# A change to a kernel

A Trainium2 kernel in raw Bass. Each change is traced through the code before it is run; then its result is given, and at the end why.

## The inputs

The reference program's inputs, by name, type and shape:

~~~text
r_dense_features: float32 [512, 128]
ids: int32 [512, 26]
tbl_0: float32 [1000, 128]
tbl_1: float32 [12500, 128]
tbl_2: float32 [1000, 128]
tbl_3: float32 [12500, 128]
tbl_4: float32 [1000, 128]
tbl_5: float32 [1250, 128]
tbl_6: float32 [12500, 128]
tbl_7: float32 [12500, 128]
tbl_8: float32 [125000, 128]
tbl_9: float32 [12500, 128]
tbl_10: float32 [12500, 128]
tbl_11: float32 [12500, 128]
tbl_12: float32 [1250, 128]
tbl_13: float32 [1000, 128]
tbl_14: float32 [1250, 128]
tbl_15: float32 [12500, 128]
tbl_16: float32 [1000, 128]
tbl_17: float32 [1000, 128]
tbl_18: float32 [12500, 128]
tbl_19: float32 [1250, 128]
tbl_20: float32 [1000, 128]
tbl_21: float32 [1000, 128]
tbl_22: float32 [1000, 128]
tbl_23: float32 [1000, 128]
tbl_24: float32 [1000, 128]
tbl_25: float32 [1000, 128]
W_top1: float32 [607, 512]
b_top1: float32 [512]
W_top2: float32 [512, 256]
b_top2: float32 [256]
W_top3: float32 [256, 1]
~~~

## The kernel

This version passes the check below.

~~~python
from contextlib import ExitStack
import concourse.bass as bass
from concourse import mybir
B = 512
D = 128
VOCAB = [1000, 12500, 1000, 12500, 1000, 1250, 12500, 12500, 125000, 12500, 12500, 12500, 1250, 1000,
         1250, 12500, 1000, 1000, 12500, 1250, 1000, 1000, 1000, 1000, 1000, 1000]
NT = len(VOCAB)
F = NT + 1
P = 128
T = B // P
QS = 32
SLOTS = P // 4
H1, H2 = 512, 256
N1, N2 = H1 // P, H2 // P
WARM = 4, 6
HOT_FROM = [0, 0, 0, 0, 0, 0, 0, 2, 2, 2, 2]
HOT = len(HOT_FROM)
EARLY = HOT_FROM.count(0)
HOT_ROWS = min(VOCAB)
HR = 8
HP = HOT_ROWS // HR
HALVES = [slice(0, HR // 2), slice(HR // 2, HR)]
HA = HP // 16 * 16
STEPS = 3 * HR
RAWS = 3
LANDED = 32
SPREAD = [2, 4, 7, HOT]
HOT_TABLES = [i for i in range(NT) if VOCAB[i] == HOT_ROWS][:HOT]
TABLES = HOT_TABLES + [i for i in range(NT) if i not in HOT_TABLES]
FEATURES = [0] + [1 + i for i in TABLES]
FIRST_GATHERED = [sum(t >= start for start in HOT_FROM) for t in range(T)]
ROW0 = [sum(NT - FIRST_GATHERED[u] for u in range(t)) - FIRST_GATHERED[t] for t in range(T)]
ROWS = sum(NT - first for first in FIRST_GATHERED)
GROUPS = [[range(a, min(a + 4, NT)) for a in range(first, NT, 4)] for first in FIRST_GATHERED]
SHIFTS = (F - 1) // 2
ZROWS = F + SHIFTS
PAIRS = F * SHIFTS
PC = 3
KP = PAIRS // PC
PF = F // PC
GRAM_PARTS = 8
PART = SLOTS // GRAM_PARTS
WHOLE = [(0, F, 0), (F, ZROWS, 0)]
SECOND_END = 2 * PF + SHIFTS
PIECES = [(0, PF, 0), (PF + 1, F, PF + 1), (F, SECOND_END, 0), (SECOND_END, ZROWS, SECOND_END - F)]
PIECES_READ = [1, 3, 4]
KEEP_WARM = 4
AFTER_HOT = [[], [("group", 0, 0)], [("group", 0, 1)], [("dense",)], [("group", 0, 2)], [("group", 0, 3)], [("group", 0, 4)]]
ITEMS = []
for _i in range(EARLY):
    ITEMS += [("hot", _i)] + AFTER_HOT[_i]
ITEMS += [("group", 1, 0), ("group", 1, 1), ("group", 1, 2), ("hot", 7), ("group", 1, 3), ("group", 1, 4)]
ITEMS += [("hot", 8), ("group", 2, 0), ("group", 2, 1), ("hot", 9), ("hot", 10), ("group", 2, 2), ("group", 2, 3)]
ITEMS += [("group", 3, 0), ("group", 3, 1), ("group", 3, 2), ("group", 3, 3)]
BANKS, _turned = [], 0
for _item in ITEMS:
    BANKS.append((2 + _item[1] % 2 if _item[1] <= EARLY else 2) if _item[0] == "hot" else _turned % 2)
    _turned += _item[0] != "hot"
BY_VECTOR = [("group", 3, 1)]
EYE, B1 = 0, P
PACKED = B1 + N1
def by_vector(item):
    return item in BY_VECTOR
def hot_columns(i):
    return slice(HOT_FROM[i] * P, B)
def copies(n, vector):
    return sum(by_vector(x) == vector for x in ITEMS[: n + 1])
def hot_done(i):
    return ITEMS.index(("hot", i)) + 1
def zs_done(t, c):
    if t < T - 1:
        return len(WHOLE) * (t + 1)
    return len(WHOLE) * t + PIECES_READ[c]
def pair_rows():
    rows = []
    for f in range(F):
        for k in range(1, SHIFTS + 1):
            lo, hi = sorted((FEATURES[f], FEATURES[(f + k) % F]))
            rows.append(D + lo * F - lo * (lo + 1) // 2 + hi - lo - 1)
    return rows
def build(nc, dense, ids, hot_ids, hot_rows, tables, w1, w2, b2, w3, packed, out, ids_half):
    fp32, bf16, fp16, i32 = mybir.dt.float32, mybir.dt.bfloat16, mybir.dt.float16, mybir.dt.int32
    ALU = mybir.AluOpType
    ACT = mybir.ActivationFunctionType
    with ExitStack() as ctx:
        def sb(name, shape, dt=fp32):
            return ctx.enter_context(nc.sbuf_tensor(name, shape, dt))
        def pb(name, shape):
            return ctx.enter_context(nc.psum_tensor(name, shape, fp32))
        def sem(name):
            return ctx.enter_context(nc.semaphore(name))
        def top(x):
            return x.bitcast(bf16)[..., 1::2]
        idx = sb("idx", [P, T, NT], i32)
        dense_rows = sb("dense_rows", [P, T, D])
        rows = sb("rows", [P, ROWS, D])
        xt = sb("xt", [D, T, P, F])
        xd = sb("xd", [D, T, P])
        small = sb("small", [P, PACKED])
        eye = small[:, EYE : EYE + P]
        b1s = small[:, B1 : B1 + N1]
        hot_row = sb("hot_row", [HP, HR])
        ids_first = sb("ids_first", [1, 2 * B], i32)
        ids16_first = sb("ids16_first", [1, 2 * B], fp16)
        ones16 = sb("ones16", [1, P], fp16)
        ids_rows = sb("ids_rows", [HOT - 2, B], i32)
        ids16 = sb("ids16", [HOT - 2, B], fp16)
        idb = sb("idb", [P, HOT, B], fp16)
        raw = [sb(f"raw{i}", [HP, HR, D]) for i in range(RAWS)]
        rest = [sb(f"rest{i}", [HP, HR, D]) for i in range(2)]
        low = [sb(f"low{i}", [HP, HR, D], bf16) for i in range(2)]
        onehot = [sb(f"onehot{i}", [HP, HR, B], bf16) for i in range(2)]
        idle = sb("idle", [P, 512], bf16)
        zs = sb("zs", [P, ZROWS * QS])
        flat = sb("flat", [P, PAIRS])
        pairs = sb("pairs", [KP, PC, P])
        w1s = sb("w1s", [P, 2 + PC, H1])
        w1d = sb("w1d", [P, H1])
        w2s = sb("w2s", [P, N1, H2])
        ones = sb("ones", [1, P], bf16)
        b2s = sb("b2s", [1, H2])
        b2_rest = sb("b2_rest", [1, H2])
        b2_low = sb("b2_low", [1, H2], bf16)
        w3s = sb("w3s", [P, H2])
        h1 = sb("h1", [P, N1, P])
        weighted = sb("weighted", [P, H2])
        ysq = sb("ysq", [P, T, QS])
        yt = sb("yt", [P, T, QS])
        p_tr = [pb(f"p_tr{i}", [P, 512]) for i in range(2)]
        p_gram = pb("p_gram", [P, SLOTS * QS])
        p_pair = pb("p_pair", [P, 512])
        p_hot = pb("p_hot", [P, 512])
        p_h1 = pb("p_h1", [P, 512])
        p_h2 = pb("p_h2", [P, 512])
        p_items = p_tr + [p_hot, p_h1]
        p_last_pairs = [p_pair, p_tr[0], p_tr[1]]
        s_ids = sem("s_ids")
        s_hot_row = sem("s_hot_row")
        s_ids_first = sem("s_ids_first")
        s_ids16_first = sem("s_ids16_first")
        s_ids_rows = sem("s_ids_rows")
        s_ids16 = sem("s_ids16")
        s_ids_half = sem("s_ids_half")
        s_idb = [sem(f"s_idb{i}") for i in range(len(SPREAD) - 1)]
        s_bcast = sem("s_bcast")
        s_idb_first = sem("s_idb_first")
        s_idb_second = sem("s_idb_second")
        s_dense = sem("s_dense")
        s_small = sem("s_small")
        s_w1d_in = sem("s_w1d_in")
        s_w1p = sem("s_w1p")
        s_w2 = sem("s_w2")
        s_w3 = sem("s_w3")
        s_b2 = sem("s_b2")
        s_b2_rest = sem("s_b2_rest")
        s_b2_parts = sem("s_b2_parts")
        s_first_raw = [sem(f"s_first_raw{h}") for h in range(2)]
        s_raw = [sem(f"s_raw{i}") for i in range(RAWS)]
        s_rows = [[sem(f"s_rows{t}_{g}") for g in range(len(GROUPS[t]))] for t in range(T)]
        s_idle = sem("s_idle")
        s_ones = sem("s_ones")
        s_clear = sem("s_clear")
        s_w1d = sem("s_w1d")
        s_rest = sem("s_rest")
        s_low = sem("s_low")
        s_onehot = sem("s_onehot")
        s_tr = sem("s_tr")
        s_act = sem("s_act")
        s_dve = sem("s_dve")
        s_gram = sem("s_gram")
        s_zs = sem("s_zs")
        s_flat = sem("s_flat")
        s_pt = sem("s_pt")
        s_pairs = sem("s_pairs")
        s_pairs_dve = sem("s_pairs_dve")
        s_l1 = sem("s_l1")
        s_h1 = sem("s_h1")
        s_h1_dve = sem("s_h1_dve")
        s_l2 = sem("s_l2")
        s_sum = sem("s_sum")
        s_y = sem("s_y")
        s_out = sem("s_out")
        block = ctx.enter_context(nc.Block())
        def raw_landed(i):
            return s_raw[i % RAWS], LANDED * (i // RAWS + (i % RAWS != 0))
        @block.sync
        def _(sp):
            def load_hot(i):
                table = tables[HOT_TABLES[i]].rearrange("(p k) d -> p k d", k=HR)
                for part in (slice(0, HA), slice(HA, HP)):
                    sp.dma_start(raw[i % RAWS][part, :, :], table[part, :, :]).then_inc(s_raw[i % RAWS], 16)
            def spread_ids(n):
                a, b = SPREAD[n : n + 2]
                rows_of = bass.AP(ids_half.tensor, ids_half.offset + (a - 2) * B, [[0, P], [B, b - a], [1, B]])
                sp.dma_start(idb[:, a:b, :], rows_of).then_inc(s_idb[n], 16)
            sp.dma_start(idx[:, :, :], ids.rearrange("(t p) f -> p t f", p=P)).then_inc(s_ids, 16)
            first = tables[HOT_TABLES[0]].rearrange("(p k) d -> p k d", k=HR)
            for h, half in enumerate(HALVES):
                for part in (slice(0, HA), slice(HA, HP)):
                    sp.dma_start(raw[0][part, half, :], first[part, half, :]).then_inc(s_first_raw[h], 16)
            sp.wait_ge(s_ids16, 1)
            sp.dma_start(ids_half, ids16[:, :]).then_inc(s_ids_half, 16)
            load_hot(1)
            sp.wait_ge(s_ids_half, 16)
            spread_ids(0)
            load_hot(2)
            sp.dma_start(dense_rows[:, :, :], dense.rearrange("(t p) d -> p t d", p=P)).then_inc(s_dense, 16)
            spread_ids(1)
            w1_pairs = w1[2 * D :, :].rearrange("(c p) n -> p c n", p=KP)
            w2_rows = w2.rearrange("(k p) n -> p k n", p=P)
            for i in range(RAWS, HOT):
                sp.wait_ge(s_tr, hot_done(i - RAWS))
                load_hot(i)
                if i == RAWS:
                    sp.dma_start(w1s[:, 0:2, :], w1[0 : 2 * D, :].rearrange("(k p) n -> p k n", p=D)).then_inc(s_w1d_in, 16)
                    spread_ids(2)
                elif i <= RAWS + PC:
                    c = i - RAWS - 1
                    sp.dma_start(w1s[0:KP, 2 + c, :], w1_pairs[:, c, :]).then_inc(s_w1p, 16)
                elif i == RAWS + PC + 1:
                    sp.dma_start(w2s[:, :, :], w2_rows).then_inc(s_w2, 16)
            for t in range(T):
                sp.wait_ge(s_y, t + 1)
                sp.dma_start(out[t * P : (t + 1) * P, :].rearrange("(q s) o -> q (s o)", s=QS), yt[0:P:QS, t, :]).then_inc(s_out, 16)
            sp.wait_ge(s_out, 16 * T)
        @block.gpsimd
        def _(pool):
            pool.wait_ge(s_ids, 16)
            for t in range(T):
                for g, group in enumerate(GROUPS[t]):
                    for j in group:
                        pool.indirect_dma_start(
                            rows[:, ROW0[t] + j, :], None, tables[TABLES[j]],
                            bass.IndirectOffsetOnAxis(ap=idx[:, t, j : j + 1], axis=0),
                        ).then_inc(s_rows[t][g], 16)
        def copy_out(copy, n):
            kind, *which = ITEMS[n]
            bank = p_items[BANKS[n]]
            if kind == "group":
                t, g = which
                size, f = len(GROUPS[t][g]), 1 + GROUPS[t][g][0]
                dst = xt[:, t, :, f : f + size].rearrange("d b f -> d f b")
                return copy(dst, bank[:, 0 : size * P].rearrange("d (f b) -> d f b", f=size))
            f, t0 = (1 + which[0], HOT_FROM[which[0]]) if which else (0, 0)
            return copy(xt[:, t0:, :, f], bank[:, t0 * P :].rearrange("d (t b) -> d t b", b=P))
        @block.scalar
        def _(act):
            act.dma_start(ids_first[:, :], hot_ids[0:2, :].rearrange("(o a) b -> o (a b)", o=1)).then_inc(s_ids_first, 16)
            act.dma_start(hot_row[:, :], hot_rows).then_inc(s_hot_row, 16)
            act.dma_start(ids_rows[:, :], hot_ids[2:, :]).then_inc(s_ids_rows, 16)
            act.dma_start(small[:, :], packed).then_inc(s_small, 16)
            act.dma_start(b2s[:, :], b2).then_inc(s_b2, 16)
            act.dma_start(w3s[:, :], w3.to_broadcast([P, H2])).then_inc(s_w3, 16)
            act.wait_ge(s_bcast, 2)
            nc.scalar.copy(idb[0:HP, 1, :], p_tr[1][0:HP, :]).then_inc(s_idb_second, 1)
            def copy_here(*item):
                n = ITEMS.index(item)
                act.wait_ge(s_tr, n + 1)
                if item == ("dense",):
                    nc.scalar.copy(xd[:, :, :], p_items[BANKS[n]][:, :].rearrange("d (t b) -> d t b", b=P))
                copy_out(nc.scalar.copy, n).then_inc(s_act, 1)
            def pick(t, c, end):
                z = zs[:, :]
                shift = 1 if t == T - 1 and c == 0 else QS
                z = bass.AP(z.tensor, z.offset + shift + c * PF * (QS + 1), [z.ap[0], [QS + 1, (end - c) * PF], [shift, SHIFTS]])
                act.wait_ge(s_zs, zs_done(t, end - 1))
                if t:
                    act.wait_ge(s_pt, t)
                once = flat[:, c * KP : end * KP].rearrange("p (f k) -> p f k", k=SHIFTS)
                nc.scalar.copy(once, z).then_inc(s_flat, 1)
            def pairs_out(t):
                act.wait_ge(s_pt, t + 1)
                if t:
                    act.wait_ge(s_l1, t)
                for a, b in ((0, 1), (1, PC)):
                    turned = p_pair[0:KP, a * P : b * P].rearrange("p (c b) -> p c b", b=P)
                    nc.scalar.copy(pairs[:, a:b, :], turned).then_inc(s_pairs, 1)
            def relu(t, outputs):
                act.wait_ge(s_l1, t + 1)
                if t:
                    act.wait_ge(s_l2, t)
                for n in outputs:
                    nc.scalar.activation(h1[:, n, :], p_h1[:, n * P : (n + 1) * P], ACT.Relu,
                                         bias=b1s[:, n : n + 1]).then_inc(s_h1, 1)
            for i in range(EARLY):
                copy_here("hot", i)
                for item in AFTER_HOT[i]:
                    copy_here(*item)
            act.wait_ge(s_small, 16)
            copy_here("group", 1, 0)
            copy_here("group", 1, 1)
            copy_here("group", 1, 2)
            copy_here("hot", 7)
            pick(0, 0, PC)
            pairs_out(0)
            copy_here("group", 1, 3)
            copy_here("group", 1, 4)
            relu(0, range(N1))
            copy_here("hot", 8)
            copy_here("group", 2, 0)
            copy_here("group", 2, 1)
            copy_here("hot", 9)
            pick(1, 0, PC)
            copy_here("hot", 10)
            pairs_out(1)
            copy_here("group", 2, 2)
            copy_here("group", 2, 3)
            relu(1, range(N1))
            copy_here("group", 3, 0)
            pick(2, 0, PC)
            pairs_out(2)
            relu(2, range(N1))
            copy_here("group", 3, 2)
            copy_here("group", 3, 3)
            def last_pairs_out(c):
                act.wait_ge(s_pt, T + c)
                nc.scalar.copy(pairs[:, c, :], p_last_pairs[c][0:KP, 0:P]).then_inc(s_pairs, 1)
            pick(T - 1, 0, 1)
            act.wait_ge(s_l1, T - 1)
            last_pairs_out(0)
            pick(T - 1, 1, 2)
            pick(T - 1, 2, 3)
            last_pairs_out(2)
            relu(T - 1, range(N1 // 2))
        @block.vector
        def _(dve):
            nc.vector.memset(idle[:, :], 0.0).then_inc(s_idle, 1)
            nc.vector.memset(ones16[:, :], 1.0)
            dve.wait_ge(s_ids_first, 16)
            nc.vector.tensor_copy(ids16_first[:, :], ids_first[:, :]).then_inc(s_ids16_first, 1)
            dve.wait_ge(s_ids_rows, 16)
            nc.vector.tensor_copy(ids16[:, :], ids_rows[:, :]).then_inc(s_ids16, 1)
            nc.vector.memset(ones[:, :], 1.0).then_inc(s_ones, 1)
            nc.vector.memset(ysq[:, :, :], 0.0)
            dve.wait_ge(s_bcast, 1)
            nc.vector.tensor_copy(idb[0:HP, 0, :], p_tr[0][0:HP, :]).then_inc(s_idb_first, 1)
            dve.wait_ge(s_hot_row, 16)
            def compare(i):
                if i == 0:
                    dve.wait_ge(s_idb_first, 1)
                elif i == 1:
                    dve.wait_ge(s_idb_second, 1)
                else:
                    dve.wait_ge(s_idb[sum(i >= start for start in SPREAD) - 1], 16)
                if i >= 2:
                    dve.wait_ge(s_tr, hot_done(i - 2))
                cols = hot_columns(i)
                for k in range(HR):
                    nc.vector.tensor_scalar(onehot[i % 2][:, k, cols], idb[0:HP, i, cols], hot_row[:, k : k + 1], None,
                                            ALU.is_equal).then_inc(s_onehot, 1)
            def split(i):
                if i:
                    dve.wait_ge(*raw_landed(i))
                for h, half in enumerate(HALVES):
                    if i == 0:
                        dve.wait_ge(s_first_raw[h], LANDED)
                    words = raw[i % RAWS][:, half, :]
                    nc.vector.tensor_sub(rest[i % 2][:, half, :], words, top(words)).then_inc(s_rest, 1)
                for h, half in enumerate(HALVES):
                    dve.wait_ge(s_rest, 2 * i + h + 1)
                    words = rest[i % 2][:, half, :]
                    nc.vector.tensor_sub(low[i % 2][:, half, :], words, top(words)).then_inc(s_low, 1)
            def turn_gram(t):
                z = zs[:, :].rearrange("p (g f) -> p g f", f=QS)
                gram = p_gram[:, :].rearrange("p (s g) -> p g s", g=QS)
                dve.wait_ge(s_gram, t + 1)
                if t:
                    dve.wait_ge(s_flat, t)
                for a, b, g in WHOLE if t < T - 1 else PIECES:
                    nc.vector.transpose(z[:, a:b, :], gram[:, g : g + b - a, :]).then_inc(s_zs, 1)
            def copy_here(*item):
                n = ITEMS.index(item)
                dve.wait_ge(s_tr, n + 1)
                copy_out(nc.vector.tensor_copy, n).then_inc(s_dve, 1)
            def results_out(t):
                if t == 0:
                    dve.wait_ge(s_w3, 16)
                dve.wait_ge(s_l2, t + 1)
                nc.vector.scalar_tensor_tensor(weighted[:, :], p_h2[:, 0:H2], 0.0, w3s[:, :], ALU.max, ALU.mult,
                                               accum_out=ysq[:, t, 0:1]).then_inc(s_sum, 1)
                dve.wait_ge(s_sum, t + 1)
                nc.vector.transpose(yt[:, t, :], ysq[:, t, :]).then_inc(s_y, 1)
            for i in range(EARLY + 2):
                if i == 3:
                    dve.wait_ge(s_b2, 16)
                    nc.vector.tensor_sub(b2_rest[:, :], b2s[:, :], top(b2s[:, :])).then_inc(s_b2_rest, 1)
                    dve.wait_ge(s_b2_rest, 1)
                    nc.vector.tensor_sub(b2_low[:, :], b2_rest[:, :], top(b2_rest[:, :])).then_inc(s_b2_parts, 1)
                if i == 4:
                    nc.vector.memset(p_gram[:, :], 0.0).then_inc(s_clear, 1)
                if i == 6:
                    dve.wait_ge(s_w1d_in, 16)
                    nc.vector.tensor_add(w1d[:, :], w1s[:, 0, :], w1s[:, 1, :]).then_inc(s_w1d, 1)
                compare(i)
                split(i)
            turn_gram(0)
            compare(9)
            split(9)
            compare(10)
            split(10)
            results_out(0)
            turn_gram(1)
            results_out(1)
            turn_gram(2)
            copy_here("group", 3, 1)
            results_out(2)
            turn_gram(3)
            dve.wait_ge(s_pt, T + 1)
            dve.wait_ge(s_l1, T - 1)
            nc.vector.tensor_copy(pairs[:, 1, :], p_last_pairs[1][0:KP, 0:P]).then_inc(s_pairs_dve, 1)
            dve.wait_ge(s_l1, T + 1)
            dve.wait_ge(s_l2, T - 1)
            for n in range(N1 // 2, N1):
                nc.vector.tensor_scalar(h1[:, n, :], p_hot[:, (n - 2) * P : (n - 1) * P], b1s[:, n : n + 1], 0.0,
                                        ALU.add, ALU.max).then_inc(s_h1_dve, 1)
            results_out(T - 1)
        @block.tensor
        def _(pe):
            order = []
            def through(last, *item):
                order.append(item)
                assert ITEMS[len(order) - 1] == item
                last.then_inc(s_tr, 1)
            def bank_free(n):
                if BANKS[n] in BANKS[:n]:
                    last = max(m for m in range(n) if BANKS[m] == BANKS[n])
                    vector = by_vector(ITEMS[last])
                    pe.wait_ge(s_dve if vector else s_act, copies(last, vector))
            def features_copied(t):
                n = max(n for n, x in enumerate(ITEMS) if x[0] == "group" and x[1] == t or x[0] == "hot" and HOT_FROM[x[1]] <= t)
                pe.wait_ge(s_act, copies(n, False))
                if copies(n, True):
                    pe.wait_ge(s_dve, copies(n, True))
            def select(i, a=0, b=STEPS):
                n = ITEMS.index(("hot", i))
                cols = hot_columns(i)
                if a == 0:
                    bank_free(n)
                    if i:
                        pe.wait_ge(*raw_landed(i))
                for step in range(a, b):
                    j, k = divmod(step, HR)
                    h = k // (HR // 2)
                    if j == 0 and i < EARLY:
                        pe.wait_ge(s_onehot, HR * i + k + 1)
                    elif step == 0:
                        pe.wait_ge(s_onehot, HR * (i + 1))
                    if k % (HR // 2) == 0:
                        if j == 0 and i == 0:
                            pe.wait_ge(s_first_raw[h], LANDED)
                        elif j == 1:
                            pe.wait_ge(s_rest, 2 * i + h + 1)
                        elif j == 2:
                            pe.wait_ge(s_low, 2 * i + h + 1)
                    part = top(raw[i % RAWS][:, k, :]) if j == 0 else top(rest[i % 2][:, k, :]) if j == 1 else low[i % 2][:, k, :]
                    last = nc.tensor.matmul(p_items[BANKS[n]][:, cols], part, onehot[i % 2][:, k, cols],
                                            start=step == 0, stop=step == STEPS - 1)
                if b == STEPS:
                    through(last, "hot", i)
            def turn_dense():
                n = ITEMS.index(("dense",))
                bank_free(n)
                pe.wait_ge(s_dense, 16)
                for t in range(T):
                    last = nc.tensor.transpose(p_items[BANKS[n]][:, t * P : (t + 1) * P], dense_rows[:, t, :], eye)
                through(last, "dense")
            def turn_group(t, g):
                n = ITEMS.index(("group", t, g))
                if (t, g) == (0, 0):
                    pe.wait_ge(s_idb_first, 1)
                elif (t, g) == (0, 1):
                    pe.wait_ge(s_idb_second, 1)
                bank_free(n)
                pe.wait_ge(s_rows[t][g], 16 * len(GROUPS[t][g]))
                for m, j in enumerate(GROUPS[t][g]):
                    last = nc.tensor.transpose(p_items[BANKS[n]][:, m * P : (m + 1) * P], rows[:, ROW0[t] + j, :], eye)
                through(last, "group", t, g)
            def gram(t, part):
                if part == 0:
                    features_copied(t)
                    if t:
                        pe.wait_ge(s_zs, zs_done(t - 1, PC - 1))
                    else:
                        pe.wait_ge(s_clear, 1)
                for s in range(part * PART, (part + 1) * PART):
                    for q in range(4):
                        x = xt[:, t, q * SLOTS + s, :]
                        last = nc.tensor.matmul(p_gram[q * QS : q * QS + F, s * QS : s * QS + F], x, x, start=True, stop=True)
                if part == GRAM_PARTS - 1:
                    last.then_inc(s_gram, 1)
            def layer1_bank(t, n):
                if t == T - 1 and n >= N1 // 2:
                    return p_hot[:, (n - 2) * P : (n - 1) * P]
                return p_h1[:, n * P : (n + 1) * P]
            def layer1_dense(t, outputs=range(N1)):
                for n in outputs:
                    if n == 0:
                        if t:
                            pe.wait_ge(s_h1, N1 * t)
                        else:
                            pe.wait_ge(s_w1d, 1)
                            pe.wait_ge(s_act, copies(ITEMS.index(("hot", EARLY)), False))
                    nc.tensor.matmul(layer1_bank(t, n), w1d[:, n * P : (n + 1) * P], xd[:, t, :],
                                     start=n == 0 or t == T - 1 and n == N1 // 2, stop=False, skip_group_check=True)
            def turn_pairs(t, c, bank):
                pe.wait_ge(s_flat, t + (c + 1 if t == T - 1 else 1))
                return nc.tensor.transpose(bank, flat[:, c * KP : (c + 1) * KP], eye)
            def turn_all_pairs(t):
                if t:
                    pe.wait_ge(s_pairs, 2 * t)
                for c in range(PC):
                    last = turn_pairs(t, c, p_pair[0:KP, c * P : (c + 1) * P])
                last.then_inc(s_pt, 1)
            def layer1(t, n, c):
                return nc.tensor.matmul(layer1_bank(t, n), w1s[0:KP, 2 + c, n * P : (n + 1) * P], pairs[:, c, :],
                                        start=False, stop=c == PC - 1, skip_group_check=True)
            def layer1_first(t):
                if t == 0:
                    pe.wait_ge(s_w1p, 16 * PC)
                pe.wait_ge(s_pairs, 2 * t + 1)
                for n in range(N1):
                    layer1(t, n, 0)
            def layer1_others(t):
                pe.wait_ge(s_pairs, 2 * t + 2)
                for n in range(N1):
                    for c in range(1, PC):
                        last = layer1(t, n, c)
                last.then_inc(s_l1, 1)
            def layer2_bias(t):
                if t == 0:
                    pe.wait_ge(s_w2, 16)
                    pe.wait_ge(s_b2_parts, 1)
                    pe.wait_ge(s_ones, 1)
                else:
                    pe.wait_ge(s_y, t)
                for n, part in enumerate((top(b2s[:, :]), top(b2_rest[:, :]), b2_low[:, :])):
                    nc.tensor.matmul(p_h2[:, 0:H2], ones[:, :], part, start=n == 0, stop=False)
            def layer2(t, k):
                if t == T - 1 and k >= N1 // 2:
                    pe.wait_ge(s_h1_dve, k - 1)
                else:
                    pe.wait_ge(s_h1, N1 * t + k + 1)
                last = nc.tensor.matmul(p_h2[:, 0:H2], h1[:, k, :], w2s[:, k, :], start=False, stop=k == N1 - 1)
                if k == N1 - 1:
                    last.then_inc(s_l2, 1)
            def keep_warm(bank, count):
                for _ in range(count):
                    nc.tensor.matmul(bank[:, :], idle[:, 0:P], idle[:, :], start=True, stop=True)
            pe.wait_ge(s_idle, 1)
            keep_warm(p_h1, WARM[0])
            pe.wait_ge(s_ids16_first, 1)
            for n in range(2):
                nc.tensor.matmul(p_tr[n][0:HP, :], ones16[:, 0:HP], ids16_first[:, n * B : (n + 1) * B],
                                 start=True, stop=True).then_inc(s_bcast, 1)
            keep_warm(p_h1, WARM[1])
            for i in range(EARLY):
                select(i)
                if i == 0:
                    pe.wait_ge(s_small, 16)
                for kind, *which in AFTER_HOT[i]:
                    if kind == "dense":
                        turn_dense()
                    else:
                        turn_group(*which)
            select(7, 0, HR)
            for part in range(GRAM_PARTS):
                gram(0, part)
                select(7, HR + 2 * part, HR + 2 * part + 2)
                if part in (1, 3, 5):
                    turn_group(1, part // 2)
            select(8, 0, 2 * HR)
            layer1_dense(0)
            turn_all_pairs(0)
            turn_group(1, 3)
            layer1_first(0)
            turn_group(1, 4)
            layer1_others(0)
            gram(1, 0)
            select(8, 2 * HR, 2 * HR + 4)
            gram(1, 1)
            select(8, 2 * HR + 4)
            gram(1, 2)
            layer2_bias(0)
            layer2(0, 0)
            turn_group(2, 0)
            gram(1, 3)
            layer2(0, 1)
            select(9, 0, 4)
            gram(1, 4)
            layer2(0, 2)
            select(9, 4, 8)
            gram(1, 5)
            layer2(0, 3)
            select(9, 8, 12)
            turn_group(2, 1)
            gram(1, 6)
            select(9, 12, 18)
            gram(1, 7)
            select(9, 18)
            layer1_dense(1)
            select(10)
            turn_all_pairs(1)
            turn_group(2, 2)
            layer1_first(1)
            turn_group(2, 3)
            layer1_others(1)
            layer2_bias(1)
            layer2(1, 0)
            for part in range(GRAM_PARTS):
                gram(2, part)
                if part < N1 - 1:
                    layer2(1, part + 1)
                elif part < 2 * N1 - 1:
                    layer1_dense(2, [part - N1 + 1])
                if part == 5:
                    turn_group(3, 0)
            turn_group(3, 1)
            turn_all_pairs(2)
            layer1_first(2)
            layer1_others(2)
            layer2_bias(2)
            for k in range(N1):
                layer2(2, k)
            turn_group(3, 2)
            turn_group(3, 3)
            for part in range(GRAM_PARTS):
                gram(T - 1, part)
                if part < N1:
                    layer1_dense(T - 1, [part])
            layer2_bias(T - 1)
            keep_warm(p_tr[1], KEEP_WARM)
            pe.wait_ge(s_pairs, 2 * (T - 1))
            turn_pairs(T - 1, 0, p_last_pairs[0][0:KP, 0:P]).then_inc(s_pt, 1)
            pe.wait_ge(s_pairs, 2 * T - 1)
            layer1(T - 1, 0, 0)
            turn_pairs(T - 1, 1, p_last_pairs[1][0:KP, 0:P]).then_inc(s_pt, 1)
            layer1(T - 1, 1, 0)
            turn_pairs(T - 1, 2, p_last_pairs[2][0:KP, 0:P]).then_inc(s_pt, 1)
            layer1(T - 1, 2, 0)
            layer1(T - 1, 3, 0)
            pe.wait_ge(s_pairs_dve, 1)
            for n in range(N1):
                layer1(T - 1, n, 1)
            pe.wait_ge(s_pairs, 2 * T)
            for n in range(N1):
                last = layer1(T - 1, n, 2)
                if n % 2:
                    last.then_inc(s_l1, 1)
            for k in range(N1):
                layer2(T - 1, k)
def kernel(**inputs):
    import numpy as np
    import concourse.bacc as bacc
    from concourse.bass_utils import run_bass_kernel_spmd as run
    nc = bacc.Bacc("TRN2", target_bir_lowering=False, num_devices=1)
    arrays = {}
    def given(name, a):
        a = np.ascontiguousarray(a)
        arrays[name] = a
        return nc.dram_tensor(name, a.shape, mybir.dt.from_np(a.dtype), kind="ExternalInput").ap()
    w1 = np.asarray(inputs["W_top1"])
    order = list(range(D)) + list(range(w1.shape[0] - D, w1.shape[0])) + pair_rows()
    rows = np.arange(HOT_ROWS, dtype=np.float32).reshape(HP, HR)
    packed = np.concatenate([np.eye(P, dtype=np.float32), np.asarray(inputs["b_top1"]).reshape(N1, P).T], axis=1)
    args = [
        given("dense", inputs["r_dense_features"]),
        given("ids_", np.asarray(inputs["ids"])[:, TABLES]),
        given("hot_ids", np.asarray(inputs["ids"])[:, HOT_TABLES].T),
        given("hot_rows", rows),
        [given(f"table{i}", inputs[f"tbl_{i}"]) for i in range(NT)],
        given("w1", w1[order]),
        given("w2", inputs["W_top2"]),
        given("b2", np.asarray(inputs["b_top2"]).reshape(1, H2)),
        given("w3", np.asarray(inputs["W_top3"]).reshape(1, H2)),
        given("packed", packed),
        nc.dram_tensor("out", (B, 1), mybir.dt.float32, kind="ExternalOutput").ap(),
        nc.dram_tensor("ids_half", (HOT - 2, B), mybir.dt.float16).ap(),
    ]
    build(nc, *args)
    return run(nc, [arrays], core_ids=[0]).results[0]["out"]
~~~

## The check

Each version is built for the chip and then run in the instruction-level simulator with its race detector on. The run must end, and the outputs must be finite and agree with the reference within bounds. A version can fail by a data race, a semaphore race, a deadlock, NaN or inf, wrong values, a read of memory that it has not written, or a refusal by the build. The simulator fills memory that was never written with NaN and refuses most reads of bytes that still belong to an earlier tile.

## Change 1, to the kernel above

~~~diff
--- before.py
+++ after.py
@@ -14,7 +14,7 @@
 H1, H2 = 512, 256
 N1, N2 = H1 // P, H2 // P
 WARM = 4, 6
-HOT_FROM = [0, 0, 0, 0, 0, 0, 0, 2, 2, 2, 2]
+HOT_FROM = [0, 0, 0, 0, 0, 0, 0, 2, 2]
 HOT = len(HOT_FROM)
 EARLY = HOT_FROM.count(0)
 HOT_ROWS = min(VOCAB)
@@ -45,19 +45,18 @@
 SECOND_END = 2 * PF + SHIFTS
 PIECES = [(0, PF, 0), (PF + 1, F, PF + 1), (F, SECOND_END, 0), (SECOND_END, ZROWS, SECOND_END - F)]
 PIECES_READ = [1, 3, 4]
-KEEP_WARM = 4
+KEEP_WARM = 6
 AFTER_HOT = [[], [("group", 0, 0)], [("group", 0, 1)], [("dense",)], [("group", 0, 2)], [("group", 0, 3)], [("group", 0, 4)]]
 ITEMS = []
 for _i in range(EARLY):
     ITEMS += [("hot", _i)] + AFTER_HOT[_i]
 ITEMS += [("group", 1, 0), ("group", 1, 1), ("group", 1, 2), ("hot", 7), ("group", 1, 3), ("group", 1, 4)]
-ITEMS += [("hot", 8), ("group", 2, 0), ("group", 2, 1), ("hot", 9), ("hot", 10), ("group", 2, 2), ("group", 2, 3)]
-ITEMS += [("group", 3, 0), ("group", 3, 1), ("group", 3, 2), ("group", 3, 3)]
+ITEMS += [("hot", 8)] + [("group", 2, g) for g in range(5)] + [("group", 3, g) for g in range(5)]
 BANKS, _turned = [], 0
 for _item in ITEMS:
     BANKS.append((2 + _item[1] % 2 if _item[1] <= EARLY else 2) if _item[0] == "hot" else _turned % 2)
     _turned += _item[0] != "hot"
-BY_VECTOR = [("group", 3, 1)]
+BY_VECTOR = [("group", 3, 1), ("group", 3, 3)]
 EYE, B1 = 0, P
 PACKED = B1 + N1
 def by_vector(item):
@@ -300,19 +299,18 @@
             copy_here("hot", 8)
             copy_here("group", 2, 0)
             copy_here("group", 2, 1)
-            copy_here("hot", 9)
             pick(1, 0, PC)
-            copy_here("hot", 10)
             pairs_out(1)
             copy_here("group", 2, 2)
             copy_here("group", 2, 3)
+            copy_here("group", 2, 4)
             relu(1, range(N1))
             copy_here("group", 3, 0)
             pick(2, 0, PC)
             pairs_out(2)
+            copy_here("group", 3, 2)
             relu(2, range(N1))
-            copy_here("group", 3, 2)
-            copy_here("group", 3, 3)
+            copy_here("group", 3, 4)
             def last_pairs_out(c):
                 act.wait_ge(s_pt, T + c)
                 nc.scalar.copy(pairs[:, c, :], p_last_pairs[c][0:KP, 0:P]).then_inc(s_pairs, 1)
@@ -339,12 +337,8 @@
             def compare(i):
                 if i == 0:
                     dve.wait_ge(s_idb_first, 1)
-                elif i == 1:
+                else:
                     dve.wait_ge(s_idb_second, 1)
-                else:
-                    dve.wait_ge(s_idb[sum(i >= start for start in SPREAD) - 1], 16)
-                if i >= 2:
-                    dve.wait_ge(s_tr, hot_done(i - 2))
                 cols = hot_columns(i)
                 for k in range(HR):
                     nc.vector.tensor_scalar(onehot[i % 2][:, k, cols], idb[0:HP, i, cols], hot_row[:, k : k + 1], None,
@@ -361,6 +355,23 @@
                     dve.wait_ge(s_rest, 2 * i + h + 1)
                     words = rest[i % 2][:, half, :]
                     nc.vector.tensor_sub(low[i % 2][:, half, :], words, top(words)).then_inc(s_low, 1)
+            def mixed(i):
+                parts = raw[i % RAWS], rest[i % 2], low[i % 2]
+                dve.wait_ge(s_idb[sum(i >= start for start in SPREAD) - 1], 16)
+                dve.wait_ge(s_tr, hot_done(i - 2))
+                cols = hot_columns(i)
+                for n in range(4):
+                    for k in (2 * n, 2 * n + 1):
+                        nc.vector.tensor_scalar(onehot[i % 2][:, k, cols], idb[0:HP, i, cols], hot_row[:, k : k + 1], None,
+                                                ALU.is_equal).then_inc(s_onehot, 1)
+                    level, h = divmod(n, 2)
+                    if n == 0:
+                        dve.wait_ge(*raw_landed(i))
+                    if level:
+                        dve.wait_ge(s_rest, 2 * i + h + 1)
+                    words = parts[level][:, HALVES[h], :]
+                    nc.vector.tensor_sub(parts[level + 1][:, HALVES[h], :], words, top(words)).then_inc(
+                        s_low if level else s_rest, 1)
             def turn_gram(t):
                 z = zs[:, :].rearrange("p (g f) -> p g f", f=QS)
                 gram = p_gram[:, :].rearrange("p (s g) -> p g s", g=QS)
@@ -381,30 +392,29 @@
                                                accum_out=ysq[:, t, 0:1]).then_inc(s_sum, 1)
                 dve.wait_ge(s_sum, t + 1)
                 nc.vector.transpose(yt[:, t, :], ysq[:, t, :]).then_inc(s_y, 1)
-            for i in range(EARLY + 2):
-                if i == 3:
-                    dve.wait_ge(s_b2, 16)
-                    nc.vector.tensor_sub(b2_rest[:, :], b2s[:, :], top(b2s[:, :])).then_inc(s_b2_rest, 1)
-                    dve.wait_ge(s_b2_rest, 1)
-                    nc.vector.tensor_sub(b2_low[:, :], b2_rest[:, :], top(b2_rest[:, :])).then_inc(s_b2_parts, 1)
+            for i in range(HOT):
                 if i == 4:
                     nc.vector.memset(p_gram[:, :], 0.0).then_inc(s_clear, 1)
                 if i == 6:
                     dve.wait_ge(s_w1d_in, 16)
                     nc.vector.tensor_add(w1d[:, :], w1s[:, 0, :], w1s[:, 1, :]).then_inc(s_w1d, 1)
-                compare(i)
-                split(i)
+                if i < 2:
+                    compare(i)
+                    split(i)
+                else:
+                    mixed(i)
+            dve.wait_ge(s_b2, 16)
+            nc.vector.tensor_sub(b2_rest[:, :], b2s[:, :], top(b2s[:, :])).then_inc(s_b2_rest, 1)
+            dve.wait_ge(s_b2_rest, 1)
+            nc.vector.tensor_sub(b2_low[:, :], b2_rest[:, :], top(b2_rest[:, :])).then_inc(s_b2_parts, 1)
             turn_gram(0)
-            compare(9)
-            split(9)
-            compare(10)
-            split(10)
             results_out(0)
             turn_gram(1)
             results_out(1)
             turn_gram(2)
             copy_here("group", 3, 1)
             results_out(2)
+            copy_here("group", 3, 3)
             turn_gram(3)
             dve.wait_ge(s_pt, T + 1)
             dve.wait_ge(s_l1, T - 1)
@@ -569,8 +579,8 @@
                 select(7, HR + 2 * part, HR + 2 * part + 2)
                 if part in (1, 3, 5):
                     turn_group(1, part // 2)
+            layer1_dense(0)
             select(8, 0, 2 * HR)
-            layer1_dense(0)
             turn_all_pairs(0)
             turn_group(1, 3)
             layer1_first(0)
@@ -580,31 +590,23 @@
             select(8, 2 * HR, 2 * HR + 4)
             gram(1, 1)
             select(8, 2 * HR + 4)
-            gram(1, 2)
             layer2_bias(0)
-            layer2(0, 0)
-            turn_group(2, 0)
-            gram(1, 3)
-            layer2(0, 1)
-            select(9, 0, 4)
-            gram(1, 4)
-            layer2(0, 2)
-            select(9, 4, 8)
-            gram(1, 5)
-            layer2(0, 3)
-            select(9, 8, 12)
+            for part in range(2, GRAM_PARTS):
+                gram(1, part)
+                if part < 2 + N1:
+                    layer2(0, part - 2)
+                if part == 5:
+                    turn_group(2, 0)
             turn_group(2, 1)
-            gram(1, 6)
-            select(9, 12, 18)
-            gram(1, 7)
-            select(9, 18)
             layer1_dense(1)
-            select(10)
+            pe.wait_ge(s_act, copies(ITEMS.index(("hot", HOT - 1)), False))
+            keep_warm(p_hot, KEEP_WARM)
             turn_all_pairs(1)
             turn_group(2, 2)
             layer1_first(1)
             turn_group(2, 3)
             layer1_others(1)
+            turn_group(2, 4)
             layer2_bias(1)
             layer2(1, 0)
             for part in range(GRAM_PARTS):
@@ -616,20 +618,22 @@
                 if part == 5:
                     turn_group(3, 0)
             turn_group(3, 1)
+            keep_warm(p_hot, KEEP_WARM)
             turn_all_pairs(2)
+            turn_group(3, 2)
             layer1_first(2)
             layer1_others(2)
             layer2_bias(2)
             for k in range(N1):
                 layer2(2, k)
-            turn_group(3, 2)
             turn_group(3, 3)
+            layer1_dense(T - 1)
+            layer2_bias(T - 1)
+            turn_group(3, 4)
+            keep_warm(p_pair, KEEP_WARM)
             for part in range(GRAM_PARTS):
                 gram(T - 1, part)
-                if part < N1:
-                    layer1_dense(T - 1, [part])
-            layer2_bias(T - 1)
-            keep_warm(p_tr[1], KEEP_WARM)
+            keep_warm(p_tr[1], 3)
             pe.wait_ge(s_pairs, 2 * (T - 1))
             turn_pairs(T - 1, 0, p_last_pairs[0][0:KP, 0:P]).then_inc(s_pt, 1)
             pe.wait_ge(s_pairs, 2 * T - 1)
~~~

### Trace

1. The hunks in order.
   - `HOT_FROM` has 9 entries. HOT = 9 and EARLY = 7. This alters `idb`, `ids_rows`, `ids_half`, GROUPS, ROWS and `s_rows`.
   - KEEP_WARM is 6. ITEMS loses hot 9 and 10 and gives tiles 2 and 3 five groups each. BY_VECTOR gains group (3,3).
   - Scalar: copies of hot 9/10 go, (2,4) and (3,4) arrive, and (3,2) moves ahead of `relu(2)`.
   - Vector: `compare` is cut to i < 2, and `mixed` takes i = 2..8. The b2 split moves after the loop, and copy (3,3) is added.
   - Tensor: `layer1_dense(0)` precedes `select(8)`. Selects 9/10 go, `keep_warm` writes p_hot, p_pair and p_tr[1], and `layer1_dense(3)`/`layer2_bias(3)` precede gram 3.

2. Shapes. FIRST_GATHERED = [7, 7, 9, 9].
   - ROWS = 19+19+17+17 = 72 (was 68), and ROW0[2] = 38-9 = 29, so its first row is 38, directly after 37.
   - `rows` grows 4·512 = 2048 B per partition and `idb` shrinks 2·1024 = 2048 B. The two cancel.
   - Two more row semaphores are made; the total stays far below 256.
   - SPREAD = [2, 4, 7, 9]. `spread_ids(2)` reads `ids_half` rows 5 and 6 of 7, in bounds.
   - Groups of tiles 2/3 start at 9, 13, 17, 21, 25. The last has size 1, and both copy sides are [D, 1, 128].
   - Does the feature order still match w1? `pair_rows` uses FEATURES, built from the same TABLES, and hot i goes to feature 1+i. It matches.

3. ITEMS numbered: hot0 0, hot1 1, g00 2, hot2 3, g01 4, hot3 5, dense 6, hot4 7, g02 8, hot5 9, g03 10, hot6 11, g04 12, g10 13, g11 14, g12 15, hot7 16, g13 17, g14 18, hot8 19, g20..g24 20..24, g30..g34 25..29. Turn banks: g13 1, g14 0, g20 1, g21 0, g22 1, g23 0, g24 1, g30 0, g31 1, g32 0, g33 1, g34 0. Hot7 uses p_h1, hot8 p_hot. Does the PE meet `assert ITEMS[len(order) - 1] == item`? It issues g10, g11, g12 in parts 1, 3, 5 and ends hot7 in part 7. Then come g13, g14, the end of select(8), g20 to g24, g30, g31, g32, g33 and g34. Yes.

4. Sync queue. The loop is i = 3..8. At 3 it sends w1 and `spread_ids(2)`, at 4 to 6 the pair chunks, at 7 w2, and at 8 only the table. `s_w1p` reaches 48 and `s_w2` 16, so no load is lost by the shorter loop.

5. `mixed(i)`, i = 2. It waits `s_idb[0]` and `s_tr` hot_done(0) = 1.
   - n = 0: compares k 0,1, waits `raw_landed(2)` = s_raw[2] ≥ 32, writes rest half 0 (s_rest 5).
   - n = 1: compares k 2,3, rest half 1 (s_rest 6).
   - n = 2: compares k 4,5, `wait_ge(s_rest, 5)`, low half 0.
   - n = 3: compares k 6,7, waits 6, low half 1.

   Eight onehot, two rest and two low increments arise in the order that `select` expects. Its waits `HR * i + k + 1`, `2 * i + h + 1` still name the same writes.
   For i = 8 it waits s_idb[2], s_tr 12 and s_raw[2] ≥ 96, which is loads 2, 5, 8.
   Could `onehot[0]`, `rest[0]` or `low[0]` still be read by select(6)? `hot_done(i - 2)` closes that, since s_tr is incremented by select's last matmul.
   Could load i+3 overwrite raw while it is subtracted? It waits hot_done(i), and select(i) waits `s_rest` for both halves. Closed; the same chain keeps the next s_raw increments behind both waits.
   Vector's rest-to-low read after write has the explicit semaphore that the Trainium skill asks for between two dependent vector operations.

6. Vector now finishes mixed(8) before `turn_gram(0)`. Is there a cycle? mixed(8) needs hot6 done and load 8, which needs hot5 done; both lie before select(7). The b2 split needs only its own load. PE's select(8, 0, 16) needs mixed(8), and `turn_all_pairs(0)` needs `turn_gram(0)`, whose gram(0) is already issued. `layer2_bias(0)` waits `s_b2_parts`, made before turn_gram(0). No cycle.

7. `layer1_dense(0)`, moved earlier, writes p_h1, the bank hot7 used. It waits `copies(ITEMS.index(("hot", EARLY)), False)`, 17 scalar copies through hot7. Scalar copies hot7 before `pick(0...)`, needing only s_tr 17. select(8) uses p_hot, freed by hot6's copy, so the open p_h1 group is not touched.

8. Tile 1. gram(1,0) waits 19 scalar copies (through g14) and s_zs 2. Parts 2..5 issue layer2(0, 0..3); relu(0) follows g14's copy and s_l1 1. g20 waits g13's copy and g21 waits g14's. `layer1_dense(1)` waits s_h1 4. Then the new `keep_warm(p_hot, KEEP_WARM)`: is hot8 still being copied? The line above waits `copies(ITEMS.index(("hot", HOT - 1)), False)` = 20, exactly through hot8. Scalar gets there after relu(0). No collision.
   turn_all_pairs(1) needs pick(1), which needs turn_gram(1), gram 2 and s_flat 1; vector's results_out(0) before it needs l2 1, issued at part 5.
   g22 waits g20's copy, g23 g21's, and g24 g22's. Scalar copies g22 after pairs_out(1), all ahead of what it needs.

9. Tile 2. relu(1) follows g24's copy; PE issues g24 before layer2(1,0). gram(2) waits 25 scalar copies, through g24. g30 waits g23, and g31 waits g24. The second p_hot warming has no reader left. g32 (bank 0) waits 26 scalar copies, through g30; scalar does g30 before pick(2). Then scalar does pairs_out(2), g32, relu(2): PE issued g32 before `layer1_first(2)`, so relu is not stranded.

10. g33 (bank 1) follows g31, a vector copy: `s_dve` ≥ 1. Vector copies g31 after turn_gram(2), before results_out(2). `layer1_dense(3)` waits s_h1 12, so relu(2) has read p_h1. Outputs 2 and 3 go to p_hot with start at n = 2; by the Trainium skill's PSUM page that clears the whole bank's bits, so n = 3 overwrites the warming zeros. `layer2_bias(3)` waits s_y 3, from results_out(2), which precedes vector's g33 copy and needs l2 3 only. g34 (bank 0) waits copies(27, False) = 27, through g32. All met.

11. `keep_warm(p_pair, ...)` before gram 3: pairs_out(2) read p_pair, and layer1_others(2) waited s_pairs 6. The open groups are in p_h1, p_hot and p_h2, so no accumulation is cleared. gram(3) waits s_act 28 (30 items less 2) and s_dve 2; scalar supplies g34 after relu(2), vector supplies g33. Those waits also free p_tr[0] and p_tr[1] for the last transposes and `keep_warm(p_tr[1], 3)`. turn_gram(3) follows copy g33, so vector does not block the gram it awaits.

12. The tail is unchanged: s_pairs 7 and 8, s_pairs_dve 1, s_l1 5. s_flat values 4, 5, 6 match three picks after three whole ones.

13. No fault appears. The riskiest new access is warming p_hot next to hot8's copy, closed by `pe.wait_ge(s_act, copies(ITEMS.index(("hot", HOT - 1)), False))`. The p_tr[1] warming after the vector-copied g33 is closed by `features_copied(3)`. The forecast is a pass, with residual doubt only in the many reordered streams.

Verdict before the run: it passes the check (chance of passing: 93 in 100).

### Result

The version passed the check. It also gave the right result on a Trainium2 chip.

## Why change 1 passed

A near version failed with a data race:

~~~text
PsumBankConflict: PSUM bank conflict (core 0): PE WRITE(p_hot) and the earlier Activation READ(p_hot) both use PSUM bank 5, partitions 0-31, and nothing orders them: the earlier instruction is Activation instruction #35 and engine PE is only synchronized with Activation instructions through #34.
Prior Instruction I-380 : ACT TensorCopy wait:S[s_tr]>=20 out=[dt.float32@xt_set+6921:[[13824, 128], [27, 256]]] in=[dt.float32@p_hot_set+256:[[512, 128], [1, 256]]]  update:S[s_act]++1
[cut]
~~~

From that version to this one:

~~~diff
--- before.py
+++ after.py
@@ -600,4 +600,5 @@
             turn_group(2, 1)
             layer1_dense(1)
+            pe.wait_ge(s_act, copies(ITEMS.index(("hot", HOT - 1)), False))
             keep_warm(p_hot, KEEP_WARM)
             turn_all_pairs(1)
~~~

The riskiest place is the first `keep_warm(p_hot, KEEP_WARM)`. `select(8)` leaves its sums in p_hot, and scalar copies them out with `copy_here("hot", 8)`. PE then overwrites the bank with zeros.

The line that keeps this right is `pe.wait_ge(s_act, copies(ITEMS.index(("hot", HOT - 1)), False))`. Hot 8 is item 19 and no vector copy comes before it, so the wait is for 20, exactly through that copy.

The near version differs only by lacking this line. Its message names PE WRITE(p_hot) against an Activation READ(p_hot) that waited `s_tr` >= 20 and read from column 256, which is hot 8's copy. PE was ordered only through Activation #34, and the read is #35. Without the line, the latest item-copy wait on PE is 19, for g14's copy. The wait `s_h1` >= 4 in `layer1_dense(1)` covers `relu(0)`, which scalar issues just before hot 8's copy. That relu's last activation is likely #34.

The rule comes from the message: accesses by two engines to one bank and partitions need an order. The Trainium skill's PSUM page says the same for two engines on one bank and quadrant.

The other warmings in the change are covered too: the second one of p_hot by the same wait, since hot 8's copy is the last read of that bank before it, p_pair by `s_pairs` 6, and p_tr[1] by gram 3's waits on `s_act` 28 and `s_dve` 2.

The trace in hindsight. The forecast was right. Step 8 decided it: it asked whether hot 8 was still being copied and closed this with the wait for 20, the line whose absence makes the near version fail. Recounted: 72 gathered rows; turn banks 0 and 1 through g34; `s_tr` 12 and `s_raw[2]` 96 for `mixed(8)`; scalar copies 17, 19, 20, 25, 26, 27 and 28; `s_dve` 2. The pass settles for this version the doubt step 13 left about the many reordered streams, and the chip run gave the right result. No step rested on left-out lines.

To carry over. When dummy matmuls are pointed at a PSUM bank that another engine evacuates, count whether the writer's latest wait reaches that very copy; here the existing waits stopped one Activation instruction short.
